# A change to a kernel

A Trainium2 kernel in Tile for eight cores. Each change is traced through the code before it is run; then its result is given, and at the end why.

## The inputs

From the reference program:

~~~python
kernel_name = 'mk_early_fusion_d1_tok_img1024_r4_e53ca8'
~~~

The reference program's inputs, by name, type and shape, before any split over the cores:

~~~text
x: bfloat16 [16, 3, 96, 96]
txt: bfloat16 [16, 32, 256]
L0_tok_cls_token: bfloat16 [1, 1, 256]
L0_tok_cls_pos_embedding: bfloat16 [1, 1, 256]
L0_tok_ln1_g: bfloat16 [768]
L0_tok_ln1_b: bfloat16 [768]
L0_tok_W: bfloat16 [768, 256]
L0_tok_bias: bfloat16 [256]
L0_tok_ln2_g: bfloat16 [256]
L0_tok_ln2_b: bfloat16 [256]
L0_attn_wq: bfloat16 [256, 256]
L0_attn_wk: bfloat16 [256, 256]
L0_attn_wv: bfloat16 [256, 256]
L0_attn_wo: bfloat16 [256, 256]
L0_ffn_gate_w: bfloat16 [8, 256]
L0_ffn_beta: bfloat16 [8]
L0_ffn_gate_proj_w: bfloat16 [8, 256, 512]
L0_ffn_up_proj_w: bfloat16 [8, 256, 512]
L0_ffn_down_proj_w: bfloat16 [8, 512, 256]
L0_ffn_shared_gate_w: bfloat16 [1, 256, 512]
L0_ffn_shared_up_w: bfloat16 [1, 256, 512]
L0_ffn_shared_down_w: bfloat16 [1, 512, 256]
~~~

## The kernel

This version passes the check below.

~~~python
import numpy as np
import concourse.bass as bass
import concourse.tile as tile
from concourse import mybir
from concourse.kernels.custom_comms.operand import DstId, remote_transfer
from concourse.libnrt import PhysicalAddress, get_dma_mask_from_physical, logical_to_physical_core_id
ACT = mybir.ActivationFunctionType
ALU = mybir.AluOpType
AX = mybir.AxisListType
BF = mybir.dt.bfloat16
F32 = mybir.dt.float32
FH = mybir.dt.float16
T = 69
NP = 36
EPS = 1e-5
def input_shard_spec():
    eight = ("core_a", "core_b", "hbm")
    return {"x": (eight, None, None, None), "txt": (eight, None, None)}
def _tables():
    bf = mybir.dt.np(BF)
    def pack(items, rows):
        cols, parts, pos = {}, [], 0
        for name, arr in items:
            full = np.zeros((rows, arr.shape[1]), np.float32)
            full[: arr.shape[0]] = arr
            cols[name] = (pos, arr.shape[1])
            parts.append(full)
            pos += arr.shape[1]
        return np.concatenate(parts, 1), cols
    eye = np.eye(128, dtype=np.float32)
    rot = np.zeros((128, 128), np.float32)
    for i in range(0, 128, 2):
        rot[i + 1, i] = -1.0
        rot[i, i + 1] = 1.0
    m8 = np.zeros((128, 8), np.float32)
    for h in range(8):
        m8[16 * h : 16 * h + 16, h] = 1
    rep = np.zeros((16, 2, 3, 112), np.float32)
    for s_ in range(2):
        for c in range(3):
            for p in range(16):
                rep[p, s_, c, 64 * s_ + 16 * c + p] = 1
    ca, cola = pack([("M8", m8), ("IR", np.concatenate([eye, rot], 1))], 128)
    selh = np.zeros((2, 76, T), np.float32)
    for b in range(2):
        selh[b, 67, 0:NP] = 1
        selh[b, 64, NP] = selh[b, 65, NP] = 1
        for i in range(32):
            selh[b, 32 * b + i, 37 + i] = 1
    selg = np.zeros((76, 100), np.float32)
    selg[66] = 1
    selt = np.zeros((76, 8), np.float32)
    for i in range(8):
        selt[68 + i, i] = 1
    seqpos = np.concatenate([np.arange(1, 37), [0], np.arange(37, 69)])
    mq = np.where(seqpos[None, :] > seqpos[:, None], -1e30, 0.0).astype(np.float32)
    mk = np.ascontiguousarray(mq.T)
    omega = 1.0 / 10000.0 ** (np.arange(64, dtype=np.float64) / 63)
    y, x = np.meshgrid(np.arange(6), np.arange(6), indexing="ij")
    y = y.reshape(-1)[:, None] * omega[None]
    x = x.reshape(-1)[:, None] * omega[None]
    pe = np.concatenate([np.sin(x), np.cos(x), np.sin(y), np.cos(y)], 1).astype(np.float32)
    pet = np.zeros((T, 256), np.float32)
    pet[:NP] = pe
    cb, colb = pack(
        [("SELH0", selh[0]), ("SELH1", selh[1]), ("SELG", selg), ("SELT", selt), ("MQ", mq), ("MK", mk)], 76)
    freqs = 1.0 / 10000.0 ** (np.arange(0, 16, 2, dtype=np.float64) / 16)
    ang = seqpos[:, None] * freqs[None, :]
    cos = np.repeat(np.cos(ang), 2, axis=1).T
    sin = np.repeat(np.sin(ang), 2, axis=1).T
    cs = np.stack([np.tile(cos, (8, 1)), np.tile(sin, (8, 1))], 1)
    cs = np.concatenate([cs.reshape(128, -1), eye[:, :T]], 1)
    return rep.reshape(16, -1).astype(bf), ca.astype(bf), cola, cb.astype(bf), colb, cs.astype(np.float32), pet
def _to_rank0(arm, buf, src, sem):
    rank = arm.logical % 8
    node = arm.node_id_4 & 1
    first = (arm.logical - rank) % 128
    here = logical_to_physical_core_id(first + rank, node, trn_type="TRN2")
    there = logical_to_physical_core_id(first, node, trn_type="TRN2")
    pa = PhysicalAddress.from_phys(there)
    return remote_transfer(
        dst_ids=[DstId(rid=pa.rid, pnc=pa.pnc)],
        dma_engine_mask=get_dma_mask_from_physical(here, there),
        remote_sem=sem,
        src=src,
        dst=buf[:, rank],
    )
def _arrivals(arm):
    node = arm.node_id_4 & 1
    phys = [logical_to_physical_core_id(i, node, trn_type="TRN2") for i in range(8)]
    return sum(get_dma_mask_from_physical(p, phys[0]).bit_count() for p in phys[1:])
def kernel(tc, ins, outs):
    nc = tc.nc
    rep, ca, cola, cb_, colb, cs, pet = _tables()
    rdram = nc.inline_tensor(rep, name="ktab_r")
    adram = nc.inline_tensor(ca, name="ktab_a")
    bdram = nc.inline_tensor(cb_, name="ktab_b")
    fdram = nc.inline_tensor(cs, name="ktab_f")
    pdram = nc.inline_tensor(pet, name="ktab_p")
    mm = nc.tensor.matmul
    V_, A_, G_ = nc.vector, nc.scalar, nc.gpsimd
    def bc(ap, shape):
        return ap.broadcast_to(shape)
    with tc.sbuf_pool(name="sb", bufs=1) as sb:
        def S(shape, name, dt=BF):
            return sb.tile(shape, dt, name=name)
        X = S([112, 2, 36, 16], "X")
        Wt = S([112, 8, 256], "Wt")
        gb1 = S([16, 2, 48], "gb1")
        R = S([16, 2, 3, 112], "R")
        A = S([128, ca.shape[1]], "A")
        B = S([76, cb_.shape[1]], "B")
        CSt = S([128, 3, T], "CSt", F32)
        tt = S([76, 256], "tt")
        brow = S([1, 256], "brow")
        betab = S([T, 8], "betab")
        dum = S([128, 512], "dum")
        ones = S([128, 1], "ones")
        V_.memset(X[32:64], 0.0)
        V_.memset(dum[:], 0.0)
        V_.memset(ones[:], 1.0)
        V_.memset(Wt[32:64], 0.0)
        pe0 = S([T, 256], "pe0", F32)
        def load_x(eng, b, c):
            eng.dma_start(
                out=X[16 * c : 16 * c + 16, b].rearrange("p (g w) j -> p g (w j)", w=6),
                in_=ins["x"][b, c].rearrange("(h p) w -> p h w", p=16),
            )
        Wsrc = ins["L0_tok_W"][:, :].rearrange("(p s q c) d -> s c p q d", p=16, s=2, q=8, c=3)
        def load_w(eng, s, c):
            eng.dma_start(out=Wt[64 * s + 16 * c : 64 * s + 16 * c + 16], in_=Wsrc[s, c])
        nc.scalar.preload_act_table_set("natural_log_exp_and_others")
        nc.gpsimd.dma_start(out=R[:].rearrange("p s c d -> p (s c d)"), in_=rdram[:, :])
        nc.gpsimd.dma_start(out=gb1[:, 0], in_=ins["L0_tok_ln1_g"][:].rearrange("(p f) -> p f", p=16))
        nc.gpsimd.dma_start(out=gb1[:, 1], in_=ins["L0_tok_ln1_b"][:].rearrange("(p f) -> p f", p=16))
        load_x(nc.gpsimd, 0, 2)
        load_x(nc.gpsimd, 1, 2)
        load_x(nc.sync, 0, 0)
        load_x(nc.scalar, 0, 1)
        load_x(nc.sync, 1, 0)
        load_x(nc.scalar, 1, 1)
        load_w(nc.sync, 0, 0)
        load_w(nc.scalar, 0, 1)
        load_w(nc.sync, 1, 0)
        load_w(nc.scalar, 1, 1)
        load_w(nc.sync, 0, 2)
        load_w(nc.scalar, 1, 2)
        nc.scalar.dma_start(out=B[:], in_=bdram[:, :])
        nc.scalar.dma_start(out=pe0[:], in_=pdram[:, :])
        nc.gpsimd.dma_start(out=brow[:], in_=ins["L0_tok_bias"][:].unsqueeze(0))
        nc.gpsimd.dma_start(out=tt[66:67], in_=ins["L0_tok_ln2_g"][:].unsqueeze(0))
        nc.gpsimd.dma_start(out=tt[67:68], in_=ins["L0_tok_ln2_b"][:].unsqueeze(0))
        nc.gpsimd.dma_start(out=tt[65:66], in_=ins["L0_tok_cls_pos_embedding"][0])
        nc.gpsimd.dma_start(out=tt[64:65], in_=ins["L0_tok_cls_token"][0])
        nc.sync.dma_start(out=tt[0:64], in_=ins["txt"][:, :, :].rearrange("b t d -> (b t) d"))
        nc.sync.dma_start(out=A[:], in_=adram[:, :])
        wraw = {}
        for n in "kqvo":
            wraw[n] = S([128, 2, 256], "wraw_" + n)
            nc.sync.dma_start(out=wraw[n][:], in_=ins["L0_attn_w" + n][:, :].rearrange("(o p) i -> p o i", p=128))
        nc.gpsimd.dma_start(out=CSt[:].rearrange("p a t -> p (a t)"), in_=fdram[:, :])
        nc.gpsimd.dma_start(out=tt[68:76], in_=ins["L0_ffn_gate_w"][:, :])
        nc.gpsimd.dma_start(out=betab[:], in_=ins["L0_ffn_beta"][:].partition_broadcast(T))
        wg, wu, wd = [], [], []
        for e in range(9):
            if e == 0:
                gsrc, usrc, dsrc = (ins["L0_ffn_shared_%s_w" % n][0] for n in ("gate", "up", "down"))
            else:
                gsrc, usrc, dsrc = (ins["L0_ffn_%s_proj_w" % n][e - 1] for n in ("gate", "up", "down"))
            g = S([128, 2, 512], "wg%d" % e)
            u = S([128, 2, 512], "wu%d" % e)
            d = S([128, 4, 256], "wd%d" % e)
            nc.sync.dma_start(out=g[:], in_=gsrc.rearrange("(k p) m -> p k m", p=128))
            nc.sync.dma_start(out=u[:], in_=usrc.rearrange("(k p) m -> p k m", p=128))
            nc.sync.dma_start(out=d[:], in_=dsrc.rearrange("(m p) h -> p m h", p=128))
            wg.append(g)
            wu.append(u)
            wd.append(d)
        def ka(name, rows=128):
            p, n = cola[name]
            return A[0:rows, p : p + n]
        def kb(name, rows=76):
            p, n = colb[name]
            return B[0:rows, p : p + n]
        I128 = ka("IR")[:, 0:128]
        IR = ka("IR")
        I69 = ka("IR", T)[:, 0:T]
        I69F = CSt[0:T, 2]
        epsc = S([128, 1], "epsc", F32)
        V_.memset(epsc[:], EPS)
        mhalf = S([T, 1], "mhalf", F32)
        V_.memset(mhalf[:], -0.5)
        onef = S([1, 1], "onef", F32)
        V_.memset(onef[:], 1.0)
        V = [S([T, 16, 17], "V%d" % b, FH) for b in range(2)]
        every = [S([T, 8, 256], "every%d" % b) for b in range(2)]
        GX = S([112, 2, 36, 8], "GX")
        GL = S([112, 2, 36, 8], "GL")
        X2 = S([112, 2, 36, 8], "X2")
        XP = S([112, 2, 36, 8], "XP", F32)
        I128F = S([128, 128], "I128F", F32)
        t2T = S([128, 2, 128], "t2T", F32)
        varT = S([128, 128], "varT", F32)
        V_.memset(t2T[:], 0.0)
        V_.memset(varT[:], 1.0)
        M8 = S([128, 8, T], "M8", FH)
        for b in range(2):
            G_.memset(V[b][:], 1.0)
            G_.memset(every[b][:], 0.0)
        with tc.psum_pool(name="pa", bufs=1) as ps:
            def P1(shape, name):
                return ps.tile(shape, F32, name=name, tag="one", bufs=6)
            man = tc.manual_schedule(engines={mybir.EngineType.PE, mybir.EngineType.DVE, mybir.EngineType.Activation})
            man.__enter__()
            def rstd_of(out, var, eps, power=-0.5):
                A_.activation(out, var, ACT.Ln, bias=eps)
                A_.activation(out, out, ACT.Exp, scale=power)
            def dummy(n):
                for i in range(n):
                    mm(dps[:, 0:256], lhsT=dum[:, 0:128], rhs=dum[:, 0:256], start=True, stop=True)
            dps = ps.tile([128, 512], F32, name="dps", tag="acc0", bufs=1)
            dummy(15)
            gbp = [P1([112, 8], "gbp%d" % i) for i in range(2)]
            gbv = gb1[:].rearrange("p i (s q c) -> p i s q c", s=2, c=3)
            for i in range(2):
                for s_ in range(2):
                    for c in range(3):
                        mm(gbp[i][:], lhsT=R[:, s_, c], rhs=gbv[:, i, s_, :, c], start=(s_ + c == 0), stop=(s_ + c == 3))
            gbb = S([112, 2, 8], "gbb")
            for b in range(2):
                V_.tensor_copy(X[64:112, b, :, 0:8], X[0:48, b, :, 8:16])
            V_.tensor_copy(gbb[:, 0], gbp[0][:])
            V_.tensor_tensor(GX[:], X[:, :, :, 0:8], bc(gbb[:, 0:1].unsqueeze(1), [112, 2, 36, 8]), op=ALU.mult)
            V_.tensor_tensor(XP[:], X[:, :, :, 0:8], bc(gbb[:, 0:1].unsqueeze(1), [112, 2, 36, 8]), op=ALU.mult)
            A_.activation(X2[:], X[:, :, :, 0:8], ACT.Square)
            A_.activation(gbb[:, 1], gbp[1][:], ACT.Copy)
            gct = P1([128, 2, 2], "gct")
            sB = [P1([128, 2, 36], "sB%d" % i) for i in range(2)]
            def sums(i, src):
                for k in range(8):
                    mm(sB[i][:], lhsT=bc(ones[0:112], [112, 128]), rhs=src[:, :, :, k], start=(k == 0), stop=(k == 7))
            dummy(2)
            sums(0, X)
            dummy(3)
            sums(1, X2)
            for c in range(2):
                for k in range(8):
                    mm(gct[:, c], lhsT=Wt[:, k, 128 * c : 128 * c + 128], rhs=gbb[:, :, k],
                       start=(c == 0 and k == 0), stop=False, skip_group_check=True)
            zt = P1([128, 2, 2, 36], "zt")
            for c in range(2):
                for k in range(8):
                    mm(zt[:, c], lhsT=Wt[:, k, 128 * c : 128 * c + 128], rhs=GX[:, :, :, k],
                       start=(c == 0 and k == 0), stop=False, skip_group_check=True)
            for c in range(2):
                mm(gct[:, c, 1:2], lhsT=brow[:, 128 * c : 128 * c + 128], rhs=ones[0:1],
                   start=False, stop=(c == 1), skip_group_check=True)
            gcs = S([128, 2, 2], "gcs", F32)
            negmu = S([128, 72], "negmu", F32)
            musq = S([128, 72], "musq", F32)
            std1 = S([128, 72], "std1", F32)
            v0 = S([128, 2, 72], "v0", F32)
            epst = S([100, 1], "epst", F32)
            def flat(ap):
                return ap.rearrange("p b t -> p (b t)")
            def toks(t):
                return t[:].rearrange("p (b t) -> p b t", b=2)[:, :, 0:36]
            vT = toks(varT)
            def lo(k):
                V_.tensor_tensor(GL[:, :, :, k : k + 4], XP[:, :, :, k : k + 4], GX[:, :, :, k : k + 4], op=ALU.subtract)
            V_.tensor_scalar(negmu[:], flat(sB[0][:]), -1.0 / 768, None, op0=ALU.mult)
            A_.activation(musq[:], flat(sB[0][:]), ACT.Square, scale=1.0 / 768)
            V_.scalar_tensor_tensor(
                vT, sB[1][:], 1.0 / 768, musq[:].rearrange("p (b t) -> p b t", b=2), op0=ALU.mult, op1=ALU.subtract
            )
            lo(0)
            A_.activation(std1[:].rearrange("p (b t) -> p b t", b=2), vT, ACT.Ln, bias=epsc[:])
            A_.activation(std1[:], std1[:], ACT.Exp, scale=0.5)
            lo(4)
            A_.activation(gcs[:], gct[:], ACT.Copy)
            for k in range(8):
                for c in range(2):
                    mm(zt[:, c], lhsT=Wt[:, k, 128 * c : 128 * c + 128], rhs=GL[:, :, :, k],
                       start=False, stop=(c == 1 and k == 7), skip_group_check=True)
            A_.activation(I128F[:], I128, ACT.Copy)
            g2t = P1([100, 257], "g2")
            g2 = g2t[:, 0:256]
            mm(g2, lhsT=kb("SELG")[64:68], rhs=tt[64:68], start=True, stop=True)
            hpt = P1([T, 2, 256], "hpt")
            hp = hpt[:]
            for b in range(2):
                mm(hp[:, b], lhsT=kb("SELH%d" % b)[0:68], rhs=tt[0:68], start=True, stop=True, skip_group_check=True)
            V_.tensor_tensor(v0[:], bc(negmu[:].unsqueeze(1), [128, 2, 72]), bc(gcs[:, :, 0:1], [128, 2, 72]), op=ALU.mult)
            for c in range(2):
                V_.scalar_tensor_tensor(v0[:, c], std1[:], gcs[:, c, 1:2], v0[:, c], op0=ALU.mult, op1=ALU.add)
            for c in range(2):
                V_.tensor_tensor(
                    t2T[:, c].rearrange("p (b t) -> p b t", b=2)[:, :, 0:36],
                    v0[:, c].rearrange("p (b t) -> p b t", b=2), zt[:, c], op=ALU.add,
                )
            wqk = S([128, 2, 2, 2, 2, 128], "wqk")
            wv = S([128, 2, 256], "wv")
            wo = S([128, 2, 256], "wo")
            gT = S([128, 2, 8], "gT")
            def prep_qk(i, ic, copy):
                p = P1([128, 2, 2, 128], "wp")
                for o in range(2):
                    mm(p[:, o], lhsT=wraw["qk"[i]][:, o, 128 * ic : 128 * ic + 128], rhs=IR, start=True, stop=True)
                copy(wqk[:, ic, i], p[:].rearrange("p o r d -> p r o d"))
            def prep_vo(n, dst, copy):
                p = P1([128, 2, 256], "wp")
                for ic in range(2):
                    for o in range(2):
                        mm(
                            p[:, ic, 128 * o : 128 * o + 128],
                            lhsT=wraw[n][:, o, 128 * ic : 128 * ic + 128],
                            rhs=I128,
                            start=True,
                            stop=True,
                        )
                copy(dst[:], p[:])
            def acopy(out, in_):
                A_.activation(out, in_, ACT.Copy)
            h = [S([T, 256], "h%d" % b, F32) for b in range(2)]
            bst = S([100, 6], "bst", F32)
            mv2 = S([100, 2], "mv2", F32)
            rs2 = S([100, 1], "rs2", F32)
            t3 = S([100, 256], "t3", F32)
            g2s = S([100, 256], "g2s", F32)
            A_.activation(g2s[:], g2, ACT.Copy)
            prep_qk(1, 0, acopy)
            mm(g2t[:, 256:257], lhsT=varT[:, 0:100], rhs=I128F[:, 0:1], start=True, stop=True)
            t2p = P1([100, 256], "t2p")
            for c in range(2):
                mm(t2p[:, 128 * c : 128 * c + 128], lhsT=t2T[:, c, 0:100], rhs=I128F[:], start=True, stop=True)
            prep_qk(1, 1, acopy)
            for b in range(2):
                V_.tensor_tensor(h[b][:], hp[:, b], pe0[:], op=ALU.add)
            V_.tensor_scalar(epst[:], g2t[:, 256:257], EPS, EPS, op0=ALU.add, op1=ALU.mult)
            V_.bn_stats(bst[:], t2p[:, 0:256])
            V_.bn_aggr(mv2[:], bst[:])
            rstd_of(rs2[:], mv2[:, 1:2], epst[:])
            prep_qk(0, 0, acopy)
            V_.scalar_tensor_tensor(t3[:], t2p[:, 0:256], mv2[:, 0:1], g2s[:], op0=ALU.subtract, op1=ALU.mult)
            prep_qk(0, 1, acopy)
            G_.tensor_copy(M8[:], bc(ka("M8").unsqueeze(2), [128, 8, T]))
            def LN2(b):
                lo = 64 * b
                V_.scalar_tensor_tensor(
                    h[b][0:36], t3[lo : lo + 36], rs2[lo : lo + 36], h[b][0:36], op0=ALU.mult, op1=ALU.add
                )
            norms, live = {}, {}
            def LNS(src, name, b):
                LNT(src, name, b)
                LNR(name, b)
            def LNT(src, name, b, late=False):
                st = S([T, 6], "%sst_%d" % (name, b), F32)
                mv = S([T, 2], "%smv_%d" % (name, b), F32)
                rs = S([T, 1], "%srs_%d" % (name, b), F32)
                norms[name, b] = mv, rs
                V_.bn_stats(st[:], src[:])
                if not late:
                    V_.bn_aggr(mv[:], st[:])
                return lambda: V_.bn_aggr(mv[:], st[:])
            def LNR(name, b, pool=False):
                mv, rs = norms[name, b]
                if pool:
                    V_.tensor_scalar(mv[:, 1:2], mv[:, 1:2], EPS, None, op0=ALU.add)
                    G_.tensor_tensor(rs[:], mv[:, 1:2], mhalf[:], op=ALU.pow)
                else:
                    rstd_of(rs[:], mv[:, 1:2], epsc[0:T])
            def LNA(dst, src, name, b):
                mv, rs = norms[name, b]
                V_.tensor_scalar(dst[:], src[:], mv[:, 0:1], rs[:], op0=ALU.subtract, op1=ALU.mult)
            def FLIP(key, src, n):
                p = live[key] = P1([128, n, T], "flip")
                for k in range(n):
                    mm(p[:, k], lhsT=src[:, 128 * k : 128 * k + 128], rhs=I69F, start=True, stop=True)
            def vcopy(out, in_):
                V_.tensor_copy(out, in_)
            def SPLIT(dst, key, copy=None):
                p = live[key]
                (copy or acopy)(dst[:, 0], p[:])
                V_.tensor_tensor(dst[:, 1], p[:], dst[:, 0], op=ALU.subtract)
            two = range(2)
            xnw = [S([128, 2, 2, T], "xn%d" % b, FH) for b in two]
            xn = [t[:, 0] for t in xnw]
            cbr = [S([128, 8, 70], "cbr%d" % b, FH) for b in two]
            xc = [S([128, 8, 2, 70], "xc%d" % b, FH) for b in two]
            h1 = [S([T, 256], "h1_%d" % b, F32) for b in two]
            xa = [S([T, 256], "xa_%d" % b, F32) for b in two]
            xf = [S([T, 256], "xf_%d" % b, F32) for b in two]
            xaT = [S([128, 2, 2, T], "xaT%d" % b, FH) for b in two]
            rc = [S([128, 2, 4, T], "rc_%d" % b, F32) for b in two]
            qkT = [S([128, 2, 2, T], "qkT%d" % b, FH) for b in two]
            kx = [S([128, 2, 8, T], "kx%d" % b, FH) for b in two]
            negmax = [S([T, 4, 4], "negmax_%d" % b) for b in two]
            PT = [S([T, 4, 4, T], "PT_%d" % b, FH) for b in two]
            On = [S([T, 2, 128], "On_%d" % b, F32) for b in two]
            OT = [S([128, 2, 2, T], "OT_%d" % b, FH) for b in two]
            rec = [S([T, 2, 8], "rec_%d" % b, F32) for b in two]
            def QK(b):
                for r in range(2):
                    qk = live["qk", b, r] = P1([128, 4, T], "qk")
                    for i in (1, 0):
                        for o in range(2):
                            for k in range(2):
                                mm(
                                    qk[:, i * 2 + o],
                                    lhsT=wqk[:, k, i, r, o, :],
                                    rhs=xaT[b][:, 0, k],
                                    start=(k == 0),
                                    stop=(k == 1),
                                )
            def VV(b):
                vp = ps.tile([T, 256], F32, name="vp", tag="acc1", bufs=1)
                for w in range(2):
                    for k in range(2):
                        mm(vp[:], lhsT=xaT[b][:, w, k], rhs=wv[:, k, :], start=(k + w == 0), stop=(k + w == 2))
                A_.activation(V[b][:, :, 0:16], vp[:].rearrange("t (h d) -> t h d", h=16), ACT.Copy)
            def RC(b, r):
                V_.tensor_tensor(rc[b][:, r], live["qk", b, r][:], bc(CSt[:, r : r + 1], [128, 4, T]), op=ALU.mult)
            def RA(b):
                V_.tensor_tensor(qkT[b][:].rearrange("p i o t -> p (i o) t"), rc[b][:, 0], rc[b][:, 1], op=ALU.add)
            def KX(b, o):
                (G_ if o else V_).tensor_tensor(kx[b][:, o], bc(qkT[b][:, 1, o : o + 1], [128, 8, T]), M8[:], op=ALU.mult)
            def SC(b, u):
                sc = live["sc", b, u] = P1([T, 4, T], "sc")
                o, j = u // 2, u % 2
                mm(sc[:], lhsT=I69, rhs=bc(kb("MQ", T).unsqueeze(1), [T, 4, T]), start=True, stop=False)
                mm(sc[:], lhsT=qkT[b][:, 0, o, :], rhs=kx[b][:, o, 4 * j : 4 * j + 4, :], start=False, stop=True)
            def MX(b, u):
                V_.tensor_reduce(negmax[b][:, u], live["sc", b, u][:], axis=AX.X, op=ALU.max, negate=True)
            def ST(b, u):
                sT = live["sT", b, u] = P1([T, 4, T], "sT")
                o, j = u // 2, u % 2
                mm(sT[:], lhsT=I69, rhs=bc(kb("MK", T).unsqueeze(1), [T, 4, T]), start=True, stop=False, skip_group_check=True)
                for hd in range(4):
                    mm(sT[:, hd], lhsT=kx[b][:, o, 4 * j + hd, :], rhs=qkT[b][:, 0, o, :], start=False, stop=False, skip_group_check=True)
                for hd in range(4):
                    mm(sT[:, hd], lhsT=bc(negmax[b][:, u, hd : hd + 1], [T, T]), rhs=I69, start=False, stop=(hd == 3), skip_group_check=True)
            def EX(b, u):
                A_.activation(PT[b][:, u], live["sT", b, u][:], ACT.Exp, scale=0.25)
            def AV(b, u):
                if u % 2 == 0:
                    live["av", b, u // 2] = P1([T, 8, 17], "av")
                av = live["av", b, u // 2]
                for hd in range(4):
                    mm(av[:, 4 * (u % 2) + hd, :], lhsT=PT[b][:, u, hd, :], rhs=V[b][:, 4 * u + hd, :], start=True, stop=True)
            def RE(b, o):
                V_.reciprocal(rec[b][:, o], live["av", b, o][:, :, 16])
            def NM(b, o, inv=True):
                av = live["av", b, o]
                if inv:
                    RE(b, o)
                V_.tensor_tensor(
                    On[b][:, o].rearrange("t (h d) -> t h d", h=8),
                    av[:, :, 0:16],
                    bc(rec[b][:, o].unsqueeze(2), [T, 8, 16]),
                    op=ALU.mult,
                )
            def FO(b, o):
                FLIP(("ot", b, o), On[b][:, o], 1)
            def FS(b, o, copy=None):
                SPLIT(OT[b][:, :, o : o + 1], ("ot", b, o), copy)
            def WO(b):
                wp = live["wo", b] = P1([T, 256], "wop")
                for k in range(2):
                    for w in range(2):
                        mm(wp[:], lhsT=OT[b][:, w, k], rhs=wo[:, k], start=(k + w == 0), stop=(k + w == 2))
            def RES(b):
                V_.tensor_tensor(h1[b][:], live["wo", b][:], h[b][:], op=ALU.add)
            bl = [S([T, 8], "bl_%d" % b, F32) for b in two]
            top = [S([T, 8], "top_%d" % b, F32) for b in two]
            sg = [S([T, 8], "sg_%d" % b, F32) for b in two]
            ce = [S([T, 8], "ce_%d" % b) for b in two]
            def GATE(b):
                lg = live["lg", b] = P1([T, 8], "lg")
                for i in range(2):
                    for k in range(2):
                        mm(lg[:], lhsT=xnw[b][:, i, k], rhs=gT[:, k, :], start=(k + i == 0), stop=(k + i == 2))
            def PICK(b, between=(None, None)):
                lg = live["lg", b]
                V_.tensor_tensor(bl[b][:], lg[:], betab[:], op=ALU.add)
                A_.activation(sg[b][:], lg[:], ACT.Tanh, scale=0.5)
                if between[0]:
                    between[0]()
                V_.max(top[b][:], bl[b][:])
                V_.tensor_scalar(sg[b][:], sg[b][:], 0.5, 0.5, op0=ALU.mult, op1=ALU.add)
                if between[1]:
                    between[1]()
                V_.scalar_tensor_tensor(ce[b][:], bl[b][:], top[b][:, 1:2], sg[b][:], op0=ALU.is_ge, op1=ALU.mult)
            def SPREAD(b):
                for g in range(2):
                    cbp = P1([128, 4, T], "cbp")
                    for e in range(4):
                        mm(cbp[:, e], lhsT=bc(ce[b][:, 4 * g + e : 4 * g + e + 1], [T, 128]), rhs=I69, start=True, stop=True)
                    acopy(cbr[b][:, 4 * g : 4 * g + 4, 0:T], cbp[:])
            def XC(b, g):
                V_.tensor_tensor(
                    xc[b][:, 4 * g : 4 * g + 4, :, 0:T],
                    bc(xn[b][:, :, 0:T].unsqueeze(1), [128, 4, 2, T]),
                    bc(cbr[b][:, 4 * g : 4 * g + 4, 0:T].unsqueeze(2), [128, 4, 2, T]),
                    op=ALU.mult,
                )
            acc = []
            def UG(e, b, act=True):
                G = P1([128, 4 * T], "G")[:]
                for m in range(4):
                    for k in range(2):
                        mm(G[:, m * T : m * T + T], lhsT=wg[e][:, k, 128 * m : 128 * m + 128], rhs=xn[b][:, k, 0:T], start=(k == 0), stop=(k == 1))
                live["G", e, b] = G
                if act:
                    SL(e, b)
            def SL(e, b):
                sl = live["sl", e, b] = sb.tile([128, 4 * T], BF, name="sl", tag="sl", bufs=6)
                A_.activation(sl[:], live["G", e, b], ACT.Silu)
            def UU(e, b, mul=True):
                U = P1([128, 4 * T], "U")[:]
                for m in range(4):
                    for k in range(2):
                        rhs = xn[b][:, k, 0:T] if e == 0 else xc[b][:, e - 1, k, 0:T]
                        mm(U[:, m * T : m * T + T], lhsT=wu[e][:, k, 128 * m : 128 * m + 128], rhs=rhs, start=(k == 0), stop=(k == 1))
                live["U", e, b] = U
                if mul:
                    MUL(e, b)
            def MUL(e, b):
                hh = live["hh", e, b] = sb.tile([128, 4, T], BF, name="hh", tag="hh", bufs=6)
                V_.tensor_tensor(hh[:].rearrange("p m t -> p (m t)"), live["sl", e, b][:], live["U", e, b], op=ALU.mult)
            def UP(e, b):
                UG(e, b)
                UU(e, b)
            def keep(n):
                for i in range(n):
                    mm(acc[1][:], lhsT=dum[:, 0:128], rhs=dum[:, 0 : 2 * T], start=True, stop=True)
            DIRECT = ((8, 1),)
            def UPH(e, b):
                live["hh", e, b] = []
                for half in range(2):
                    ms = (2 * half, 2 * half + 1)
                    G, U = P1([128, 2, T], "G"), P1([128, 2, T], "U")
                    for w, dst, x in ((wg[e], G, xn[b]), (wu[e], U, xc[b][:, e - 1])):
                        for m in ms:
                            for k in range(2):
                                mm(dst[:, m % 2], lhsT=w[:, k, 128 * m : 128 * m + 128], rhs=x[:, k, 0:T], start=(k == 0), stop=(k == 1))
                    sl = sb.tile([128, 2, T], BF, name="slh", tag="slh", bufs=2)
                    hh = sb.tile([128, 2, T], BF, name="hhh", tag="hhh", bufs=2)
                    live["hh", e, b].append(hh)
                    A_.activation(sl[:], G[:], ACT.Silu)
                    V_.tensor_tensor(hh[:], sl[:], U[:], op=ALU.mult)
            def DOWN(e, b):
                hh = live["hh", e, b]
                if (e, b) in DIRECT:
                    fo = live["fo", b] = [P1([T, 128], "fo%d" % m) for m in range(2)]
                    for ks in ((0, 1), (2, 3)):
                        for m in range(2):
                            for k in ks:
                                mm(fo[m][:], lhsT=hh[k // 2][:, k % 2], rhs=wd[e][:, k, 128 * m : 128 * m + 128],
                                   start=(k == 0), stop=False, skip_group_check=True)
                    return
                last = 8 - b
                for m in range(2):
                    for k in range(4):
                        mm(
                            acc[b][:, m], lhsT=wd[e][:, k, 128 * m : 128 * m + 128], rhs=hh[:, k],
                            start=(e == 0 and k == 0 and m == 0), stop=(e == last and k == 3 and m == 1),
                            skip_group_check=True,
                        )
            h2 = [S([128, 2, T], "h2_%d" % b, FH) for b in two]
            def TAKE(b):
                A_.activation(h2[b][:], acc[b][:], ACT.Copy)
            def TURN(b):
                if b == 0:
                    live["fo", b] = [P1([T, 128], "fo%d" % m) for m in range(2)]
                fo = live["fo", b]
                for m in range(2):
                    mm(fo[m][:], lhsT=h2[b][:, m], rhs=I128, start=(b == 0), stop=True, skip_group_check=True)
            def SEND(b):
                for m in range(2):
                    part = slice(128 * m, 128 * m + 128)
                    V_.tensor_tensor(every[b][:, 0, part], live["fo", b][m][:], h1[b][:, part], op=ALU.add)
                for arm in tc.SwitchCoreId([mybir.EngineType.Pool], n=512):
                    if arm.logical % 8:
                        co.remote_dma_fused([_to_rank0(arm, every[b], every[b][:, 0], co.sems[b].sem)])
                    else:
                        co.wait_entry_barrier(synchronizes=[every[b][:]])
                        co.wait_inc(co.sems[b], _arrivals(arm), acquire=[every[b][:]])
                dst = out[b]
                for lo, hi, at, eng in ((0, 36, 1, nc.sync), (36, 37, 0, nc.scalar if b else nc.sync), (37, 69, 37, nc.gpsimd)):
                    eng.dma_start(out=dst[at : at + hi - lo], in_=every[b][lo:hi])
            dummy(6)
            LN2(0)
            LNS(h[0], "a", 0)
            prep_vo("v", wv, acopy)
            LN2(1)
            LNA(xa[0], h[0], "a", 0)
            dummy(6)
            prep_vo("o", wo, acopy)
            ttp = P1([128, 2, 8], "ttp")
            for k in range(2):
                mm(ttp[:, k, :], lhsT=tt[:, 128 * k : 128 * k + 128], rhs=kb("SELT"), start=True, stop=True)
            dummy(4)
            FLIP("xa0", xa[0], 2)
            dummy(3)
            LNT(h[1], "a", 1)
            SPLIT(xaT[0], "xa0")
            LNR("a", 1)
            LNA(xa[1], h[1], "a", 1)
            A_.activation(gT[:], ttp[:], ACT.Copy)
            QK(0)
            RC(0, 0)
            VV(0)
            FLIP("xa1", xa[1], 2)
            dummy(2)
            RC(0, 1)
            acopy(xaT[1][:, 0], live["xa1"][:])
            RA(0)
            KX(0, 0)
            KX(0, 1)
            QK(1)
            V_.tensor_tensor(xaT[1][:, 1], live["xa1"][:], xaT[1][:, 0], op=ALU.subtract)
            RC(1, 0)
            SC(0, 0)
            SC(0, 1)
            VV(1)
            MX(0, 0)
            MX(0, 1)
            RC(1, 1)
            RA(1)
            seq = [(b, u) for b in two for u in range(4)]
            NS = len(seq)
            def pe_step(t):
                if 3 < t < NS - 2:
                    SC(*seq[t + 2])
                if t < NS:
                    ST(*seq[t])
                if t < 4:
                    SC(*seq[t + 2])
                if 0 <= t - 1 < NS:
                    AV(*seq[t - 1])
            def dve_mx(t):
                if t + 2 < NS:
                    MX(*seq[t + 2])
            def act_ex(t):
                if t < NS:
                    EX(*seq[t])
            pe_step(0); act_ex(0); dve_mx(0); KX(1, 0); KX(1, 1)
            pe_step(1); act_ex(1); dve_mx(1)
            pe_step(2); act_ex(2); dve_mx(2)
            pe_step(3); act_ex(3); NM(0, 0); dve_mx(3)
            SC(*seq[6])
            AV(*seq[3])
            NM(0, 1)
            MX(*seq[6])
            ST(*seq[4])
            EX(*seq[4])
            FO(0, 0); FS(0, 0)
            FO(0, 1); FS(0, 1)
            SC(*seq[7])
            MX(*seq[7])
            ST(*seq[5])
            EX(*seq[5])
            WO(0)
            RES(0); LNT(h1[0], "f", 0)
            ST(*seq[6])
            EX(*seq[6])
            AV(*seq[4])
            AV(*seq[5])
            NM(1, 0)
            ST(*seq[7])
            EX(*seq[7])
            dummy(1)
            AV(*seq[6])
            LNR("f", 0)
            dummy(2)
            AV(*seq[7])
            nc.scalar.preload_act_table_set("silu_and_others")
            RE(1, 1)
            FO(1, 0)
            dummy(3)
            LNA(xf[0], h1[0], "f", 0)
            FLIP("xf0", xf[0], 2)
            NM(1, 1, inv=False)
            FS(1, 0, vcopy)
            FO(1, 1)
            acopy(OT[1][:, 0, 1:2], live["ot", 1, 1][:])
            vcopy(xnw[0][:, 0], live["xf0"][:])
            dummy(1)
            V_.tensor_tensor(xnw[0][:, 1], live["xf0"][:], xnw[0][:, 0], op=ALU.subtract)
            FS(1, 1, lambda *_: None)
            co_ = tc.collective(replica_groups=[list(range(8))], shared_outs=[e[:] for e in every], sems=2)
            co = co_.__enter__()
            acc.extend(ps.tile([128, 2, T], F32, name="acc%d" % b, tag="acc%d" % b, bufs=1) for b in two)
            UG(0, 0, act=False)
            UU(0, 0, mul=False)
            GATE(0)
            WO(1)
            SL(0, 0)
            PICK(0)
            MUL(0, 0)
            UG(1, 0)
            UG(2, 0)
            SPREAD(0)
            RES(1)
            aggr = LNT(h1[1], "f", 1, late=True)
            XC(0, 0)
            aggr()
            LNR("f", 1, pool=True)
            XC(0, 1)
            UG(3, 0)
            DOWN(0, 0)
            UG(4, 0)
            UG(5, 0)
            UU(1, 0)
            UU(2, 0)
            LNA(xf[1], h1[1], "f", 1)
            UU(3, 0)
            UU(4, 0)
            DOWN(1, 0)
            DOWN(2, 0)
            FLIP("xf1", xf[1], 2)
            acopy(xnw[1][:, 0], live["xf1"][:])
            V_.tensor_tensor(xnw[1][:, 1], live["xf1"][:], xnw[1][:, 0], op=ALU.subtract)
            UU(5, 0)
            DOWN(3, 0)
            UG(0, 1)
            GATE(1)
            PICK(1)
            UU(0, 1)
            DOWN(4, 0)
            UG(6, 0)
            UU(6, 0)
            SPREAD(1)
            DOWN(5, 0)
            XC(1, 0)
            XC(1, 1)
            DOWN(0, 1)
            out = outs[0][:, :, :].rearrange("(r b) t d -> b t r d", b=2)
            order = [(1, 1), (7, 0), (2, 1), (8, 0), (3, 1), (4, 1), (5, 1), (6, 1), (7, 1), (8, 1)]
            prev = (6, 0)
            for unit in order:
                UG(*unit)
                UU(*unit)
                if unit == (7, 1):
                    UPH(8, 1)
                if unit == (4, 1):
                    TURN(0)
                    SEND(0)
                DOWN(*prev)
                if prev == (8, 0):
                    TAKE(0)
                prev = unit
                if unit == (7, 1):
                    break
            DOWN(7, 1)
            TAKE(1)
            DOWN(8, 1)
            TURN(1)
            SEND(1)
            man.__exit__(None, None, None)
            co_.__exit__(None, None, None)
~~~

## The check

Each version is built for the chip and then run in the instruction-level simulator with its race detector on. The run must end, and the outputs must be finite and agree with the reference within bounds. A version can fail by a data race, a semaphore race, a deadlock, NaN or inf, wrong values, a read of memory that it has not written, or a refusal by the build. The simulator fills memory that was never written with NaN and refuses most reads of bytes that still belong to an earlier tile. Tile gives a tile its slot at its first write; tiles of one tag take their slots in the order in which the code first writes them, while other ready work may be reordered; a deadlock over slots is found when the kernel is built. The race detector takes semaphore waits and drains, with what follows from them, as order. Queue order serves between TensorE's matmuls and transposes, except in the row-tile case below; on another engine it does not order a compute instruction's write after an earlier compute instruction's read, whatever the distance. It also counts as data races, when nothing orders them, two engines on one PSUM bank and 32-partition quadrant, reads included; two matmuls from different row tiles of one tiling mode into one bank and quadrant; and two Pool instructions in which different Q7 cores both read or both write the same 16 partitions, the cores being counted from each operand's start partition. A wait on an engine's compute instruction covers its earlier compute instructions. Most reads of SBUF or PSUM bytes last written under another tensor's name are refused, padding included.

## Change 1, to the kernel above

~~~diff
--- before.py
+++ after.py
@@ -463,13 +463,16 @@
                 FLIP(("ot", b, o), On[b][:, o], 1)
             def FS(b, o, copy=None):
                 SPLIT(OT[b][:, :, o : o + 1], ("ot", b, o), copy)
+            def WH(b):
+                wp = live["wo", b] = ps.tile([T, 256], F32, name="wop%d" % b, tag="acc1", bufs=1)
+                acopy(wp[:], h[b][:])
             def WO(b):
-                wp = live["wo", b] = P1([T, 256], "wop")
+                wp = live["wo", b]
                 for k in range(2):
                     for w in range(2):
-                        mm(wp[:], lhsT=OT[b][:, w, k], rhs=wo[:, k], start=(k + w == 0), stop=(k + w == 2))
+                        mm(wp[:], lhsT=OT[b][:, w, k], rhs=wo[:, k], start=False, stop=(k + w == 2), skip_group_check=True)
             def RES(b):
-                V_.tensor_tensor(h1[b][:], live["wo", b][:], h[b][:], op=ALU.add)
+                acopy(h1[b][:], live["wo", b][:])
             bl = [S([T, 8], "bl_%d" % b, F32) for b in two]
             top = [S([T, 8], "top_%d" % b, F32) for b in two]
             sg = [S([T, 8], "sg_%d" % b, F32) for b in two]
@@ -551,19 +554,19 @@
             def DOWN(e, b):
                 hh = live["hh", e, b]
                 if (e, b) in DIRECT:
-                    fo = live["fo", b] = [P1([T, 128], "fo%d" % m) for m in range(2)]
+                    fo = live["fo", b]
                     for ks in ((0, 1), (2, 3)):
                         for m in range(2):
                             for k in ks:
-                                mm(fo[m][:], lhsT=hh[k // 2][:, k % 2], rhs=wd[e][:, k, 128 * m : 128 * m + 128],
-                                   start=(k == 0), stop=False, skip_group_check=True)
+                                mm(fo[m], lhsT=hh[k // 2][:, k % 2], rhs=wd[e][:, k, 128 * m : 128 * m + 128],
+                                   start=False, stop=False, skip_group_check=True)
                     return
                 last = 8 - b
                 for m in range(2):
                     for k in range(4):
                         mm(
                             acc[b][:, m], lhsT=wd[e][:, k, 128 * m : 128 * m + 128], rhs=hh[:, k],
-                            start=(e == 0 and k == 0 and m == 0), stop=(e == last and k == 3 and m == 1),
+                            start=(b == 1 and e == 0 and k == 0 and m == 0), stop=(e == last and k == 3 and m == 1),
                             skip_group_check=True,
                         )
             h2 = [S([128, 2, T], "h2_%d" % b, FH) for b in two]
@@ -571,14 +574,17 @@
                 A_.activation(h2[b][:], acc[b][:], ACT.Copy)
             def TURN(b):
                 if b == 0:
-                    live["fo", b] = [P1([T, 128], "fo%d" % m) for m in range(2)]
+                    live["fo", b] = [P1([T, 128], "fo%d" % m)[:] for m in range(2)]
                 fo = live["fo", b]
                 for m in range(2):
-                    mm(fo[m][:], lhsT=h2[b][:, m], rhs=I128, start=(b == 0), stop=True, skip_group_check=True)
+                    mm(fo[m], lhsT=h2[b][:, m], rhs=I128, start=(b == 0), stop=True, skip_group_check=True)
             def SEND(b):
                 for m in range(2):
                     part = slice(128 * m, 128 * m + 128)
-                    V_.tensor_tensor(every[b][:, 0, part], live["fo", b][m][:], h1[b][:, part], op=ALU.add)
+                    if b:
+                        (acopy if m else vcopy)(every[b][:, 0, part], live["fo", b][m])
+                        continue
+                    V_.tensor_tensor(every[b][:, 0, part], live["fo", b][m], h1[b][:, part], op=ALU.add)
                 for arm in tc.SwitchCoreId([mybir.EngineType.Pool], n=512):
                     if arm.logical % 8:
                         co.remote_dma_fused([_to_rank0(arm, every[b], every[b][:, 0], co.sems[b].sem)])
@@ -654,6 +660,7 @@
             MX(*seq[6])
             ST(*seq[4])
             EX(*seq[4])
+            WH(0)
             FO(0, 0); FS(0, 0)
             FO(0, 1); FS(0, 1)
             SC(*seq[7])
@@ -661,24 +668,24 @@
             ST(*seq[5])
             EX(*seq[5])
             WO(0)
-            RES(0); LNT(h1[0], "f", 0)
+            LNT(live["wo", 0], "f", 0)
             ST(*seq[6])
             EX(*seq[6])
             AV(*seq[4])
+            ST(*seq[7])
+            LNR("f", 0)
+            EX(*seq[7])
             AV(*seq[5])
             NM(1, 0)
-            ST(*seq[7])
-            EX(*seq[7])
-            dummy(1)
             AV(*seq[6])
-            LNR("f", 0)
+            FO(1, 0)
+            nc.scalar.preload_act_table_set("silu_and_others")
+            LNA(xf[0], live["wo", 0], "f", 0)
+            RES(0)
             dummy(2)
             AV(*seq[7])
-            nc.scalar.preload_act_table_set("silu_and_others")
             RE(1, 1)
-            FO(1, 0)
-            dummy(3)
-            LNA(xf[0], h1[0], "f", 0)
+            dummy(2)
             FLIP("xf0", xf[0], 2)
             NM(1, 1, inv=False)
             FS(1, 0, vcopy)
@@ -690,7 +697,9 @@
             FS(1, 1, lambda *_: None)
             co_ = tc.collective(replica_groups=[list(range(8))], shared_outs=[e[:] for e in every], sems=2)
             co = co_.__enter__()
-            acc.extend(ps.tile([128, 2, T], F32, name="acc%d" % b, tag="acc%d" % b, bufs=1) for b in two)
+            acc.append(ps.tile([128, 2, T], F32, name="acc0", tag="acc0", bufs=1))
+            G_.memset(acc[0][:], 0.0)
+            WH(1)
             UG(0, 0, act=False)
             UU(0, 0, mul=False)
             GATE(0)
@@ -701,8 +710,8 @@
             UG(1, 0)
             UG(2, 0)
             SPREAD(0)
+            aggr = LNT(live["wo", 1], "f", 1, late=True)
             RES(1)
-            aggr = LNT(h1[1], "f", 1, late=True)
             XC(0, 0)
             aggr()
             LNR("f", 1, pool=True)
@@ -714,6 +723,7 @@
             UU(1, 0)
             UU(2, 0)
             LNA(xf[1], h1[1], "f", 1)
+            acc.append(ps.tile([128, 2, T], F32, name="acc1", tag="acc1", bufs=1))
             UU(3, 0)
             UU(4, 0)
             DOWN(1, 0)
@@ -743,6 +753,10 @@
                 UU(*unit)
                 if unit == (7, 1):
                     UPH(8, 1)
+                    fot = ps.tile([T, 2, 128], F32, name="fot", tag="acc0", bufs=1)
+                    fo = live["fo", 1] = [fot[:, m] for m in range(2)]
+                    for m in range(2):
+                        acopy(fo[m], h1[1][:, 128 * m : 128 * m + 128])
                 if unit == (4, 1):
                     TURN(0)
                     SEND(0)
~~~

### Trace

1. The hunks, in order.
- `WH(b)` is new: a PSUM tile "wop%d" in tag "acc1" (bufs=1), written by a ScalarE copy of `h[b]`. `WO` accumulates on it with `start=False`. `RES` becomes a ScalarE copy PSUM to `h1`.
- `DOWN`: the DIRECT branch uses `start=False` on `fo[m]`. The general branch has `start` only for b == 1, so `acc[0]` has none.
- `TURN`: `fo` entries become access patterns.
- `SEND`: for b == 1, copies instead of adds.
- Attention tail: `WH(0)` before `FO(0, 0)`; `LNT` and `LNA` read `live["wo", 0]`; ST, EX, AV, LNR and the dummies are reordered.
- `acc1` is no longer allocated beside `acc0`; `G_.memset(acc[0][:], 0.0)` is added; `WH(1)` is added.
- `LNT(live["wo", 1], "f", 1, late=True)` goes before `RES(1)`.
- `acc.append(... "acc1")` goes after `LNA(xf[1], ...)`.
- `fot` in tag "acc0" is seeded by ScalarE with `h1[1]`.

2. Operand legality of the new memset. `G_` is bound by `V_, A_, G_ = nc.vector, nc.scalar, nc.gpsimd`, so `G_.memset(acc[0][:], 0.0)` is issued on the Pool engine. Its destination is `ps.tile([128, 2, T], F32, name="acc0", tag="acc0", bufs=1)`, and `ps` is `tc.psum_pool(name="pa", bufs=1)`. The destination is therefore PSUM.
The Trainium skill's PSUM page says GpSimd can neither read nor write PSUM, and that a GpSimd operation with a PSUM operand fails the compiler back end's verifier. Could the call be rerouted to another engine? `G_` is not `nc.any`; it names the engine. The man schedule covers PE, DVE and Activation, and does not change the engine of a Pool instruction. All other uses of `G_` in the passing code touch SBUF: `V[b]`, `every[b]`, `M8`, `kx`, and `rs` with `mv` and `mhalf`, each from `S`. So this is the first Pool access to PSUM, and the question does not close: it leads to a refusal when the kernel is built.

3. `WH`'s operands. `acopy(wp[:], h[b][:])` is a ScalarE fp32 write to PSUM from an fp32 SBUF tile, [69, 256] on both sides: 1024 bytes of one bank. `h[0]` rows 0 to 35 are finished by `LN2(0)`, rows 36 to 68 by the add of `hp` and `pe0`. Legal.

4. Accumulation onto a ScalarE seed. Does the first `start=False` matmul add or overwrite? The skill says only TensorE changes the written-bits, and a matmul without first_mm adds where the bit is set. Tag "acc1" was written by `vp` [69, 256] in `VV(0)` and `VV(1)`. The first matmul of each has `start=True`, clearing the bits of that bank on the quadrants of 69 rows (0 to 95) and setting columns 0 to 255. `wop0` covers the same columns and rows, so its bits are set and `WO(0)` adds to `h[0]`. `wop1` follows in the same slot with no clear between, and also adds.

5. `acc[0]` without first_mm. Its slot "acc0" was `dps`; the dummies write columns 0 to 255 on 128 partitions with `start=True`. `acc[0]` spans 2*69 = 138 columns, inside 256. Bits are set, so with a zero seed the sum would be right, if the seed could be written. The numbers are sound; only the writing engine is not.

6. `keep` uses `acc[1]`, but no printed line calls `keep`, so nothing reaches an unset index. `DOWN(0, 1)` indexes `acc[1]`, after the second append. `TAKE(0)` and `DOWN(*, 0)` use `acc[0]`, after the first append. Closed.

7. Slot order of "acc1": `vp`, `vp`, `wop0`, `wop1`, `acc1`. `wop0`'s last readers are `LNA(xf[0], live["wo", 0], ...)` and `RES(0)`, both issued before `WH(1)`. `wop1`'s readers are `LNT(live["wo", 1], ...)` and `RES(1)`, ahead of `DOWN(0, 1)`, the first write of `acc1`. `WH(0)` follows the readers of `vp` from `VV(1)`, that is the copy into `V[1]`, in ScalarE order. No cycle.
Slot order of "acc0": `dps`, `acc0`, `fot`. The last dummy is `dummy(1)` before `FS(1, 1, ...)`, ahead of the memset. `fot`'s first write is issued in the iteration of unit (7, 1). Walking `order`: prev is (8, 0) in the iteration of (3, 1), so `DOWN(8, 0)` and `TAKE(0)` happen there, far ahead. `acc[0]` has been read by then. No cycle.

8. `fot` seed. Its bits: `acc[0]` set columns 0 to 137 and `dps` 0 to 255, none cleared after `dps`'s last `start=True`, which itself sets them. `fot` is 256 columns on 69 rows, all set. `DOWN(8, 1)` and `TURN(1)` (`start=(b == 0)` false) therefore add to `h1[1]`, and `SEND(1)` copies. The residual is counted once. Writer of `h1[1]`: `RES(1)`, earlier.

9. `LNT(src, ...)` reads PSUM through `src[:]`: one VectorE tensor input, legal. `LNA` with `live["wo", 0]` has one PSUM tensor and two SBUF scalars, legal. `RES` reads PSUM on ScalarE. Tile tracks same-bank pairs, so the ScalarE and VectorE reads of `wop0` are serialized.

10. The moved `FO(1, 0)` comes after `NM(1, 0)`, which writes `On[1][:, 0]`. `ST(*seq[7])` needs MX of unit 7, issued at `MX(*seq[7])` before. The tag "one" has 6 slots; `wop` leaving it lowers the pressure. `LNR("f", 0)` follows `LNT` and uses Ln and Exp ahead of the silu table preload. Nothing contradicts.

11. Weighing. Bits, seeds, slots and residuals come out consistently on the printed lines. One fault is certain and independent of any schedule: `G_.memset(acc[0][:], 0.0)` puts a PSUM operand on the Pool engine, which has no path to PSUM. It is met when the kernel is built, before any simulation, so the forecast is a refusal by the build.

Verdict before the run: the build refuses it (chance of passing: 3 in 100).

### Result

The version was refused by the build.

~~~text
ValueError: I-785 (InstMemset): outs[0], tensor 'acc0_784', is in PSUM, which the Pool engine (nc.gpsimd) cannot read or write, and the compiler refuses it. Issue this instruction on nc.vector or nc.scalar, or give it a tensor in SBUF
~~~

## Why change 1 failed

Another version passed the same check. Against the failing version:

~~~diff
--- before.py
+++ after.py
@@ -698,7 +698,7 @@
             co_ = tc.collective(replica_groups=[list(range(8))], shared_outs=[e[:] for e in every], sems=2)
             co = co_.__enter__()
             acc.append(ps.tile([128, 2, T], F32, name="acc0", tag="acc0", bufs=1))
-            G_.memset(acc[0][:], 0.0)
+            V_.memset(acc[0][:], 0.0)
             WH(1)
             UG(0, 0, act=False)
             UU(0, 0, mul=False)
~~~

The added line `G_.memset(acc[0][:], 0.0)` names the Pool engine through `V_, A_, G_ = nc.vector, nc.scalar, nc.gpsimd`. Its destination comes from `acc.append(ps.tile([128, 2, T], F32, name="acc0", tag="acc0", bufs=1))`, and `ps` is opened by `tc.psum_pool(name="pa", bufs=1)`, so the operand lies in PSUM. The build stops at InstMemset I-785 because outs[0], tensor 'acc0_784', is in PSUM, which the Pool engine cannot read or write.

The rule is stated by the message and by the Trainium skill's page on PSUM, which agree: GpSimd has no path to PSUM, and an operation there with a PSUM operand is refused. Every other use of `G_` in the kernel works on SBUF tiles, so no earlier line met the rule.

The repair changes that one line to `V_.memset(acc[0][:], 0.0)`. VectorE may write PSUM with a 4-byte dtype, and `acc0` is `F32`, so the same PSUM operand is now on an engine that may write it, and the fault is removed and not merely hidden. The memset itself stays necessary, because `DOWN(e, 0)` no longer starts its group with `start=True` and adds onto the seed; the version with it on VectorE passed the check.

On a chip. The build refuses this version, so no program exists and nothing reaches a chip.

The trace in hindsight. The forecast was right. Step 2 decided it: it resolved `G_` to `nc.gpsimd`, `acc[0]` to a tile of the PSUM pool, and named the refusal at build time.

The counts hold: 2*69 = 138 columns of `acc0` fit within the 256 columns that `dummy` writes, and [69, 256] fp32 is 1024 bytes per partition.

Steps 4, 5 and 8 reasoned about the written bits, and step 7 about slot order. The failing build tests none of them. The version with the memset on VectorE keeps those lines and passed, so in the simulator the seeds and slots stand. No step rested on left-out lines.

To carry over. When a change adds an instruction under an engine alias, resolve the alias to its engine and the operand to its pool: a Pool instruction with a PSUM tile is refused at build, however sound the value it would write.
